# A change to a kernel

A Trainium2 kernel in raw Bass. Each change is traced through the code before it is run; then its result is given, and at the end why.

## The inputs

From the reference program:

~~~python
kernel_name = 'mk_macaron_d1_jaxref_r8_0da64a'
_drawn_inputs = setup_inputs
def setup_inputs(seed: int=0):
    np.random.seed(seed)
    _w = jnp.asarray
    def _L0_attn_setup():
        import jax, jax.numpy as jnp
        import numpy as np
        BATCH, SEQ, D_EMBED, N_HEADS, D_HEAD = (1, 256, 128, 16, 64)
        MASK_VAL = 10000000000.0
        key = jax.random.key(seed)
        ks = jax.random.split(key, 5)
        s = 1.0 / np.sqrt(D_EMBED).astype(np.float32)
        return {'x': jax.random.normal(ks[0], (BATCH, SEQ, D_EMBED), jnp.float32), 'W_Q': jax.random.normal(ks[1], (N_HEADS, D_HEAD, D_EMBED), jnp.float32) * s, 'W_K': jax.random.normal(ks[2], (N_HEADS, D_HEAD, D_EMBED), jnp.float32) * s, 'W_V': jax.random.normal(ks[3], (N_HEADS, D_HEAD, D_EMBED), jnp.float32) * s, 'W_O': jax.random.normal(ks[4], (N_HEADS, D_EMBED, D_HEAD), jnp.float32) * s}
    _L0_attn_in = _L0_attn_setup()
    def _L0_ffn_setup():
        import jax, jax.numpy as jnp
        import numpy as np
        NEG_INF = jnp.float32(-1000000000.0)
        def _router(x, Wr, br, top_k=2):
            logits = jnp.einsum('bsd,de->bse', x, Wr) + br
            _, top_idx = jax.lax.top_k(logits, top_k)
            num_experts = logits.shape[-1]
            mask = jnp.any(top_idx[..., None] == jnp.arange(num_experts), axis=-2)
            sparse_logits = jnp.where(mask, logits, NEG_INF)
            weights = jax.nn.softmax(sparse_logits, axis=-1)
            return (weights, top_idx, mask)
        key = jax.random.key(seed)
        ks = jax.random.split(key, 8)
        B, S, D, E, H = (4, 256, 128, 8, 512)
        sd = 1.0 / np.sqrt(D)
        sh = 1.0 / np.sqrt(H)
        x = jax.random.normal(ks[0], (B, S, D), dtype=jnp.float32)
        Wr = jax.random.normal(ks[1], (D, E), dtype=jnp.float32) * sd
        br = jnp.zeros((E,), dtype=jnp.float32)
        W1 = jax.random.normal(ks[2], (E, D, H), dtype=jnp.float32) * sd
        b1 = jnp.zeros((E, H), dtype=jnp.float32)
        W2 = jax.random.normal(ks[3], (E, H, D), dtype=jnp.float32) * sh
        b2 = jnp.zeros((E, D), dtype=jnp.float32)
        return {'x': x, 'Wr': Wr, 'br': br, 'W1': W1, 'b1': b1, 'W2': W2, 'b2': b2}
    _L0_ffn_in = _L0_ffn_setup()
    _d = {'L0_attn_x': _L0_attn_in['x'], 'L0_attn_W_Q': _L0_attn_in['W_Q'], 'L0_attn_W_K': _L0_attn_in['W_K'], 'L0_attn_W_V': _L0_attn_in['W_V'], 'L0_attn_W_O': _L0_attn_in['W_O'], 'L0_ffn_Wr': _L0_ffn_in['Wr'], 'L0_ffn_br': _L0_ffn_in['br'], 'L0_ffn_W1': _L0_ffn_in['W1'], 'L0_ffn_b1': _L0_ffn_in['b1'], 'L0_ffn_W2': _L0_ffn_in['W2'], 'L0_ffn_b2': _L0_ffn_in['b2']}
    _x0 = _d['L0_attn_x']
    _d['L0_attn_x'] = jax.random.normal(jax.random.fold_in(jax.random.key(seed), 1), (8, 512, 128), dtype=_x0.dtype)
    del _x0
    return _d
def setup_inputs(seed=0):
    import zlib
    import numpy as np
    out = dict(_drawn_inputs(seed))
    spreads = {'L0_ffn_br': (0.0, 0.1), 'L0_ffn_b1': (0.0, 0.1), 'L0_ffn_b2': (0.0, 0.1)}
    factors = {}
    for name, (base, spread) in spreads.items():
        noise = np.random.default_rng([zlib.crc32(name.encode()), seed]).standard_normal(out[name].shape)
        drawn = base * np.exp(spread * noise) if base else spread * noise
        out[name] = jnp.asarray(drawn.astype(out[name].dtype))
    for name, factor in factors.items():
        out[name] = (out[name] * factor).astype(out[name].dtype)
    return out
~~~

## The kernel

This version passes the check below. Parts that the changes do not touch are left out, as marked.

~~~python
import concourse.bass as bass
from concourse import mybir
from contextlib import ExitStack
def macaron_block_kernel(
    nc: bass.Bass,
    x: bass.AP,
    w_q: bass.AP,
    w_k: bass.AP,
    w_v: bass.AP,
    w_o: bass.AP,
    w_r: bass.AP,
    b_r: bass.AP,
    w_1: bass.AP,
    b_1: bass.AP,
    w_2: bass.AP,
    b_2: bass.AP,
    out: bass.AP,
):
    fp32 = mybir.dt.float32
    fp32r = mybir.dt.float32r
    bf16 = mybir.dt.bfloat16
    i32 = mybir.dt.int32
    ALU = mybir.AluOpType
    ACT = mybir.ActivationFunctionType
    AX = mybir.AxisListType
    P = 128
    BATCH, SEQ, D = x.shape
    HEADS, DH, _ = w_q.shape
    TOKENS = BATCH * SEQ
    TILES = TOKENS // P
    QT = SEQ // P
    PAIRS = HEADS // 2
    STEPS = BATCH * PAIRS
    EXPERTS, _, HIDDEN = w_1.shape
    CHUNKS = HIDDEN // P
    TOP = 2
    SCALE = float(DH) ** -0.5
    EPS = 1e-5
    MASKED = -1e10
    R = 2
    TS = R * P
    ROW = D + 16
    TOK, BEST, GATE1, STEP = range(D, D + 4)
    NT = (TOP * TOKENS + EXPERTS * (TS - 1)) // TS
    def full_tiles(batches):
        return -(-(TOP * batches * SEQ - EXPERTS * (TS - 1)) // TS)
    UNITS = [(0, range(0, 1)), (0, range(1, 3)), (0, range(3, 5)), (0, range(5, BATCH)), *((1, range(b, b + 1)) for b in range(BATCH))]
# ... lines 48 to 54 stand in the diff
        return max(TABLES[1][-1][0] + EXPERTS, (TOP * (b + 1) * SEQ + EXPERTS * (TS - 1)) // TS)
# ... lines 56 to 62 stand in the diff
    with ctx:
        def sb(name, shape, dt=fp32):
            return ctx.enter_context(nc.sbuf_tensor(name, shape, dt))
        def sem(name):
            return ctx.enter_context(nc.semaphore(name))
        ident = sb("ident", [P, P])
        causal = sb("causal", [P, SEQ])
        before_bf = sb("before_bf", [P, P], bf16)
        ones_bf = sb("ones_bf", [P, P], bf16)
        ones = sb("ones", [P, P])
        wq_hi, wk_hi, wv_hi = (sb(f"w{n}_hi", [D, PAIRS * P], fp32r) for n in "qkv")
        wq_lo, wk_lo, wv_lo = (sb(f"w{n}_lo", [D, PAIRS * P], fp32r) for n in "qkv")
        wo_t = sb("wo_t", [P, PAIRS * D])
        w2_sb = sb("w2_sb", [P, EXPERTS * CHUNKS * D])
        b1_t = sb("b1_t", [P, EXPERTS * CHUNKS])
        b2_bc = sb("b2_bc", [P, EXPERTS, D])
        wr_sb = sb("wr_sb", [D, EXPERTS])
        br_bc = sb("br_bc", [P, EXPERTS])
        xg = [sb(f"xg{i}", [P, R * ROW]) for i in range(XRING)]
        w1_raw = [sb(f"w1_raw{i}", [D, HIDDEN]) for i in range(WRING)]
        xr1 = [sb(f"xr1_{i}", [P, QT, ROW])[:, :, :] for i in range(2)]
        y_sb = [sb(f"y_sb{i}", [P, R, D]) for i in range(YRING)]
        class Lots:
            def __init__(self, name, columns):
                self.columns, self.used = columns, 0
                self.t = sb(name, [P, columns])
            def __call__(self, columns):
                self.used += columns
                assert self.used <= self.columns
                return self.t[:, self.used - columns:self.used]
        xs = sb("xs", [P, TILES, D])
        lot = Lots("arena", 11776)
        xr0 = lot(TILES * ROW).rearrange("p (t d) -> p t d", t=TILES)
        b2g = [[lot(R * D).rearrange("p (r d) -> p r d", r=R) for i in range(4)]]
        lot.used = 0
        b2g.append([lot(R * D).rearrange("p (r d) -> p r d", r=R) for i in range(4)])
        lot.used = 0
        P_COL = [0, P, 3 * P, 6 * P]
        PT_COL = [0, 4 * P, 7 * P, 9 * P]
        probs = [[lot(10 * P) for h in range(2)] for i in range(2)]
        probs_t = [lot(10 * P) for h in range(2)]
        v_sb = [lot(QT * 4 * P).rearrange("p (k m) -> p k m", k=QT) for i in range(2)]
        lot.used -= 2 * QT * 4 * P
        behind_h_t = lot.used + 2 * CHUNKS * TS
        h_t = [lot(CHUNKS * TS).rearrange("p (k m) -> p k m", k=CHUNKS) for i in range(2)]
        free = [*range(4 * R * D, behind_h_t - 2 * CHUNKS * TS, SEQ), *range(behind_h_t, lot.columns - SEQ + 1, SEQ)]
        ye = [[lot.t[:, free[TOP * b + k]:free[TOP * b + k] + SEQ].rearrange("p (t d) -> p t d", t=QT) for k in range(TOP)]
              for b in range(BATCH)]
        lot = Lots("arena2", 4 * PAIRS * D + P)
        wk_nat, wq_nat, wv_nat = (lot(PAIRS * D).rearrange("p (j e) -> p j e", j=PAIRS) for n in range(3))
        wo_nat = lot(HEADS * DH).rearrange("p (a h) -> p a h", a=HEADS)
        b1_nat = lot(P)[0:EXPERTS * CHUNKS, :]
        lot.used = 0
        inv_bc = [lot(SEQ).rearrange("p (q t) -> p q t", t=QT) for i in range(2)]
        z_sb = lot(SEQ)
        xa = [lot(SEQ).rearrange("p (t d) -> p t d", t=QT) for i in range(2)]
        xc = [lot(SEQ).rearrange("p (t d) -> p t d", t=QT) for i in range(2)]
        xn_hi = [sb(f"xn_hi{i}", [D, SEQ], fp32r) for i in range(2)]
        xn_lo = [sb(f"xn_lo{i}", [D, SEQ], fp32r) for i in range(2)]
        q_hi, q_lo, k_hi, k_lo = ([sb(f"{n}{i}", [P, SEQ], fp32r) for i in range(2)] for n in ("q_hi", "q_lo", "k_hi", "k_lo"))
# ... lines 123 to 146 left out
        next_row = [sb(f"next_row{f}", [P, EXPERTS]) for f in range(2)]
        reached = sb("reached", [P, EXPERTS])
# ... lines 149 to 194 left out
        psum = ctx.enter_context(nc.psum_tensor("psum", [P, 8, 512], fp32))
        bank = [psum[:, i, :] for i in range(8)]
# ... lines 197 to 220 left out
        there_ready = sem("there_ready")
        order_ps = sem("order_ps")
        hits_ready = sem("hits_ready")
        facts_ps = sem("facts_ps")
        tabled = sem("tabled")
# ... lines 226 to 281 left out
        def starts_table(f, n):
            return n in [n0 for n0, _, _ in TABLES[f]]
        def table_of(f, n):
            return [n0 <= n < n1 for n0, n1, _ in TABLES[f]].index(True)
        def tables(f, t):
            return f * len(TABLES[0]) + t + 1
# ... lines 288 to 303 left out
        RING_A, RING_B, RING_C, O_BANK = bank[4:8]
        Q_BANK, K_BANK = bank[2:4]
        XT_BANK, AUX = bank[2], bank[3]
        WT_BANKS = [bank[0], bank[1], bank[2]]
        H_BANKS = [(bank[0], bank[1]), (bank[4], bank[5])]
        Y_BANKS = [bank[6], bank[7]]
# ... lines 310 to 326 left out
        def _(sp):
# ... lines 328 to 349 left out
            def know(f, n):
                if starts_table(f, n):
                    sp.wait_ge(tabled, tables(f, table_of(f, n)))
                known[f, n] = number_of(mybir.EngineType.SP, row_i[f], n, SPARE), expert(mybir.EngineType.SP, f, n)
            def load_tile(f, n):
# ... lines 355 to 358 left out
                if f == 0 and 0 <= n - BLANK_AT < 4:
                    if n == BLANK_AT:
                        sp.wait_ge(tabled, tables(0, 2))
                    blank_ends(0, 2 * (n - BLANK_AT), 2)
                wait(sp, w1_lo_ready, c - WRING + 1)
                sp.dma_start(w1_raw[n % WRING][:, :], w_1[bass.ds(e, 1), :, :].rearrange("o d n -> (o d) n")).then_inc(w1_loaded[n % WRING], 16)
                if starts_table(f, n):
                    t = table_of(f, n)
                    if t == len(TABLES[f]) - 1:
# ... lines 368 to 370 left out
                    if f == 0:
                        puts = TOP * QT * TABLES[f][t][2].stop
                        for j in range(UNDERWAY):
                            sp.wait_ge(x_lane[j], 16 * len(range(j, puts, UNDERWAY)))
                    else:
                        for b in TABLES[f][t][2]:
# ... lines 377 to 418 left out
        def _(pool):
# ... lines 420 to 440 left out
            for f in range(2):
                pool.iota(next_row[f][:, :], pattern=[[REGION, EXPERTS]], base=0, channel_multiplier=0,
# ... lines 443 to 527 left out
        def _(act):
# ... lines 529 to 548 left out
            def prepare_bias():
                act.wait_ge(bias_ps, 1)
                act.activation(b1_t[:, :], bank[5][:, 0:EXPERTS * CHUNKS], ACT.Copy).then_inc(bias_ready, 1)
# ... lines 552 to 564 left out
            def relu(f, n):
                c = f * NT + n
                if starts_table(f, n):
                    act.wait_ge(tabled, tables(f, table_of(f, n)))
# ... lines 569 to 577 left out
            def experts(f):
                for n in range(f, NT):
                    turning = n + 1 in TURNS[f]
# ... lines 581 to 586 left out
                    if n + 2 < NT and n + 2 not in TURNS[f]:
                        high_w(f, n + 2)
                    if f == 1 and n == 4:
                        take_rows(15, AUX)
# ... lines 591 to 658 left out
            for u in range(U1):
                for g in UNITS[u][1]:
                    take_rows(g, bank[6 + g % 2])
# ... lines 662 to 681 left out
        def _(dve):
# ... lines 683 to 689 left out
            def go_on(work, steps=1):
                for n, _ in enumerate(work):
                    if n + 1 == steps:
                        return
            def finish(work):
                for _ in work:
                    pass
# ... lines 697 to 778 left out
            def place_rows(u, source):
                f = UNITS[u][0]
                w = width(u)
                rows = rows_of(u)
                ahead = next_row[f][:, :]
                dve.wait_ge(places_ps, u + 1)
                dve.wait_ge(chain, chained[0])
                link(dve.tensor_tensor(place[:, 0:w, :], source[:, 0:w * EXPERTS].rearrange("p (t e) -> p t e", e=EXPERTS),
                                       per_expert(ahead, u), ALU.add))
                dve.tensor_tensor(ahead, ahead, source[:, w * EXPERTS:(w + 1) * EXPERTS], ALU.add).then_inc(places_taken, 1)
                dve.wait_ge(places_taken, u + 1)
                yield
                if f == 1 and u + 1 < len(UNITS):
                    link(dve.tensor_tensor(own_row[:, :], own[:, :], ahead, ALU.mult))
                    yield
                    link(dve.tensor_reduce(own_end[:, :], own_row[:, :], AX.X, ALU.add))
                    yield
                    link(dve.scalar_tensor_tensor(out=batches_ahead[:, :], in0=own_end[:, :], scalar=begins[:, 0:1],
                                                  in1=batches_ahead[:, :], op0=ALU.is_le, op1=ALU.add))
                    yield
                both = [P, TOP, w, EXPERTS]
                link(dve.tensor_tensor(at[:, :, 0:w, :], hot[:, :, 0:w, :],
                                       place[:, 0:w, :].rearrange("p (o t) e -> p o t e", o=1).broadcast_to(both), ALU.mult))
                yield
                link(dve.tensor_reduce(at_row[:, :, 0:w], at[:, :, 0:w, :], AX.X, ALU.add))
                yield
                dve.wait_ge(exp_delta, u + 1)
                link(dve.tensor_scalar(gate0[:, 0:w], e_delta[:, 0:w], 1.0, 2.0, ALU.add, ALU.mult))
                yield
                link(dve.reciprocal(gate0[:, 0:w], gate0[:, 0:w]))
                yield
                link(dve.tensor_tensor(rows[:, :, GATE1], gate0[:, 0:w], e_delta[:, 0:w], ALU.mult))
                yield
                link(dve.tensor_tensor(rows[:, :, STEP], gate0[:, 0:w], rows[:, :, GATE1], ALU.subtract))
                yield
                dve.tensor_copy(slot[f][:, :, unit_tiles(u)], at_row[:, :, 0:w]).then_inc(routed, 1)
                yield
            def seek_tiles(f, t, ahead):
                last = t == len(TABLES[f]) - 1
                link(dve.tensor_tensor(own_row[:, :], own[:, :], ahead[:, :], ALU.mult))
                yield
                link(dve.tensor_reduce(own_end[:, :], own_row[:, :], AX.X, ALU.add))
                yield
                link(dve.tensor_tensor(facts[:, 2:3], own_end[:, :], begins[:, :], ALU.subtract))
                yield
                if f == 0:
                    dve.scalar_tensor_tensor(out=there_bf[:, :], in0=facts[:, 2:3], scalar=1.0 if last else float(TS), in1=todo[f][:, :],
                                             op0=ALU.is_ge, op1=ALU.mult).then_inc(there_ready, 1)
                else:
                    link(dve.scalar_tensor_tensor(out=key[:, :], in0=batches_ahead[:, :], scalar=float(P), in1=number_f[:, :],
                                                  op0=ALU.mult, op1=ALU.add))
                    yield
                    dve.tensor_scalar(key_diag[:, :], ident[:, :], key[:, 0:1], None, ALU.mult).then_inc(key_ready, 1)
                    yield
                link(dve.scalar_tensor_tensor(out=there[:, :], in0=facts[:, 2:3], scalar=1.0 if last else float(TS), in1=todo[f][:, :],
                                              op0=ALU.is_ge, op1=ALU.mult))
                yield
                link(dve.tensor_scalar(facts_there[:, :], facts[:, :], there[:, 0:1], None, ALU.mult))
                if last:
                    dve.tensor_copy(end_i[f][:, :], ahead[:, :])
                yield
# ... lines 840 to 844 left out
            def order_tiles(f, t, source):
                n0, n1, _ = TABLES[f][t]
                w = n1 - n0
                dve.wait_ge(order_ps, tables(f, t))
                link(dve.tensor_copy(chosen[:, :], source[:, 0:1]))
                yield
                for i in range(3):
                    ins = dve.tensor_scalar(hits[:, i, 0:w], tile_no[:, 0:w], chosen[:, 0:1], facts_there[:, i:i + 1],
                                            ALU.is_equal, ALU.mult)
                ins.then_inc(hits_ready, 1)
                yield
                if t + 1 < len(TABLES[f]):
                    link(dve.scalar_tensor_tensor(out=chosen[:, :], in0=chosen[:, :], scalar=float(w), in1=there[:, :],
                                                  op0=ALU.is_lt, op1=ALU.mult))
                    yield
                    link(dve.tensor_tensor(todo[f][:, :], todo[f][:, :], chosen[:, :], ALU.subtract))
                    yield
            def write_table(f, t, source):
                n0, n1, _ = TABLES[f][t]
                cols = slice(n0, n1)
                fact = [source[:, 8 + i * NT:8 + i * NT + n1 - n0] for i in range(3)]
                dve.wait_ge(facts_ps, tables(f, t))
                dve.tensor_scalar(row_i[f][:, cols], fact[0], float(SPARE), None, ALU.add)
                if f == 0:
                    dve.tensor_scalar(row_f[:, cols], fact[0], float(SPARE), None, ALU.add)
                link(dve.tensor_copy(key_n[f][:, cols], fact[1]))
                yield
                if f == 0:
                    dve.scalar_tensor_tensor(out=to_result[:, cols], in0=tile_no[:, cols], scalar=float(TS), in1=row_f[:, cols],
                                             op0=ALU.mult, op1=ALU.subtract)
                dve.tensor_copy(rem[f][:, cols], fact[2])
                link(dve.tensor_scalar(e_i[f][:, cols], key_n[f][:, cols], -1.0, float(EXPERTS), ALU.mult, ALU.add))
                yield
                dve.tensor_scalar(e_i[f][:, cols], e_i[f][:, cols], float(EXPERTS - 1), None, ALU.min).then_inc(tabled, 1)
                yield
# ... lines 880 to 907 left out
                                         in1=hi[:, cols].bitcast(fp32), op0=ALU.mult, op1=ALU.subtract,
                                         ).then_inc(wt_lo_ready, 1)
            b2_done = {}
            def low_w(f, n):
                c = f * NT + n
                dve.wait_ge(w1_hi_ready, c + 1)
                dve.tensor_tensor(w1_lo[n % 2][:, :], w1_raw[n % WRING][:, :], w1_hi[n % 2][:, :].bitcast(fp32),
                                  ALU.subtract).then_inc(w1_lo_ready, 1)
            def low_x(f, n):
                c = f * NT + n
                dve.wait_ge(xg_hi_ready, c + 1)
                dve.tensor_tensor(xg_lo[n % 2][:, :], XT_BANK[:, 0:TS], xg_hi[n % 2][:, :].bitcast(fp32),
                                  ALU.subtract).then_inc(xg_lo_ready, 1)
            def take_row(f, n):
                c = f * NT + n
                if starts_table(f, n):
                    dve.wait_ge(tabled, tables(f, table_of(f, n)))
                e = expert(mybir.EngineType.DVE, f, n)
                row = xg[n % XRING][:, :].rearrange("p (r d) -> p r d", r=R)
                if f == 0 and n >= YRING:
                    dve.wait_ge(y_stored[n % YRING], stored(n - YRING))
                if f == 1 and n < YRING:
                    dve.wait_ge(y_stored[n % YRING], stored(last_in_place(n % YRING, NT)))
                if f == 1 and n >= YRING:
                    dve.wait_ge(y_put[n % YRING], R * stored(n - YRING))
                dve.wait_ge(xg_loaded[n % XRING], 16 * (c // XRING + 1))
                if f == 1:
                    dve.scalar_tensor_tensor(out=late[:, :], in0=slot_no[:, :], scalar=rem[f][:, n:n + 1], in1=behind[:, n, :],
                                             op0=ALU.is_ge, op1=ALU.mult)
                link(dve.scalar_tensor_tensor(out=share[:, :], in0=row[:, :, BEST], scalar=key_n[f][:, n:n + 1],
                                              in1=row[:, :, STEP], op0=ALU.is_equal, op1=ALU.mult))
                ins = dve.tensor_tensor(gate[n % 4][:, :], share[:, :], row[:, :, GATE1], ALU.add)
                if f == 0:
                    ins.then_inc(row_taken, 1)
                    dve.wait_ge(row_taken, c + 1)
                else:
                    link(dve.scalar_tensor_tensor(out=kind[:, :], in0=row[:, :, BEST], scalar=key_n[f][:, n:n + 1],
                                                  in1=late[:, :], op0=ALU.not_equal, op1=ALU.add))
                    dve.scalar_tensor_tensor(out=y_tok[n % YRING][:, :], in0=kind[:, :], scalar=float(TOKENS),
                                             in1=row[:, :, TOK].bitcast(i32), op0=ALU.mult, op1=ALU.add).then_inc(row_taken, 1)
                for r in range(R):
                    ins = dve.tensor_scalar(b2g[f][n % 4][:, r, :], b2_bc[:, bass.ds(e, 1), :].rearrange("p o d -> p (o d)"),
                                            gate[n % 4][:, r:r + 1], None, ALU.mult)
                b2_done[f, n] = mark(ins)
            def take_y(f, n):
                c = f * NT + n
                dve.wait_ge(y_ps, c + 1)
                dve.wait_ge(chain, b2_done[f, n])
                for r in range(R):
                    ins = dve.scalar_tensor_tensor(out=y_sb[n % YRING][:, r, :], in0=Y_BANKS[n % 2][:, r * D:(r + 1) * D],
                                                   scalar=gate[n % 4][:, r:r + 1], in1=b2g[f][n % 4][:, r, :],
                                                   op0=ALU.mult, op1=ALU.add)
                ins.then_inc(y_ready, 1)
            def split_for_attention(b):
                dve.wait_ge(xn_hi_ready, b + 1)
                dve.tensor_tensor(xn_lo[b % 2][:, :], RING_A, xn_hi[b % 2][:, :].bitcast(fp32),
                                  ALU.subtract).then_inc(xn_lo_ready, 1)
            def experts(f):
                if f == 0:
# ... lines 967 to 974 stand in the diff
                for n in range(f, NT):
                    turning = n + 1 in TURNS[f]
                    pace = 1 if f == 0 and n < NT - 5 else 3
                    combining = f == 1 and n >= COMBINE_AT
                    if not combining:
                        go_on(work, pace)
                    if n >= 2 and n not in TURNS[f]:
                        take_y(f, n - 2)
                    if turning:
# ... lines 984 to 995 stand in the diff
                        finish(work)
                    if f == 0 and n == NT - 4:
                        work = first_norm()
                    if f == 1 and n == 2:
                        finish(order_tiles(1, 1, AUX[:, P:]))
                    if f == 1 and n == 3:
                        finish(write_table(1, 1, AUX[:, 2 * P:]))
                        finish(work)
                    if f == 1 and n == 6:
                        take_logits(U1 + 7, AUX)
                        work = choose(U1 + 7)
                    if f == 1 and n == 8:
                        finish(work)
                    if f == 1 and n == 9:
                        work = place_rows(U1 + 7, AUX)
                    if f == 1 and n == 10:
                        finish(work)
                        work = seek_tiles(1, 2, next_row[1])
                    if f == 1 and n == 11:
                        finish(work)
                    if f == 1 and n == 12:
                        finish(compare_tiles(2, AUX))
                    if f == 1 and n == 13:
                        finish(order_tiles(1, 2, AUX[:, P:]))
                    if f == 1 and n == 14:
                        finish(write_table(1, 2, AUX[:, 2 * P:]))
                    if f == 1 and n == COMBINE_AT:
                        work = chain_of(combine(0), combine(1))
                    if turning:
# ... lines 1025 to 1031 stand in the diff
                        go_on(work, pace)
                    if n + 2 < NT and n + 2 not in TURNS[f]:
                        low_w(f, n + 2)
                take_y(f, NT - 2)
                finish(work)
                if f == 0:
                    split_for_attention(0)
                take_y(f, NT - 1)
            def split_q(i):
                dve.wait_ge(q_hi_ready, i + 1)
                dve.tensor_tensor(q_lo[i % 2][:, :], Q_BANK, q_hi[i % 2][:, :].bitcast(fp32), ALU.subtract).then_inc(qk_lo_ready, 1)
            def split_k(i):
                dve.wait_ge(k_hi_ready, i + 1)
                dve.tensor_tensor(k_lo[i % 2][:, :], K_BANK, k_hi[i % 2][:, :].bitcast(fp32), ALU.subtract).then_inc(qk_lo_ready, 1)
            def maxima(i, use, tiles):
                dve.wait_ge(s_ps, S_USES * i + use + 1)
                wait(dve, exp_done, S_USES * (i - 1))
                wait(dve, pt_ps, PT_USES * (i - 1))
                for t in tiles:
                    for h in range(2):
                        ins = dve.tensor_tensor_reduce(out=prob_tile(i, h, t), in0=score_tile(t)[:, h, :], in1=causal[:, SEQ - (t + 1) * P:SEQ],
                                                       scale=-1.0, scalar=-2.0 * MASKED, op0=ALU.add, op1=ALU.min,
                                                       accum_out=neg_max[i % 2][:, h, t:t + 1])
                ins.then_inc(max_ready, 1)
            def invert(i):
                dve.wait_ge(exp_done, S_USES * (i + 1))
                wait(dve, inv_stored, 16 * (i - 1))
                dve.reciprocal(inv_sum[i % 2][:, :, :], row_sum[i % 2][:, :, :]).then_inc(inv_ready, 1)
            def transposed(i, h):
                dve.wait_ge(pt_ps, PT_USES * i + 3 * h + 2)
                wait(dve, z_ps, i)
                dve.tensor_copy(probs_t[h][:, 4 * P:8 * P], RING_B).then_inc(pt_dve, 1)
            def divide_by_sums(i):
                dve.wait_ge(z_ps, i + 1)
                dve.wait_ge(inv_loaded[i % 2], 32 * (i // 2 + 1))
                wait(dve, o_ps, i)
                dve.tensor_tensor(z_sb.rearrange("p (t q) -> p t q", t=QT), RING_C.rearrange("p (t q) -> p t q", t=QT),
                                  inv_bc[i % 2].rearrange("p q t -> p t q"), ALU.mult).then_inc(z_ready, 1)
            def batch_of(b):
                return xs[:, b * QT:(b + 1) * QT, :]
            def add_out(b):
                dve.wait_ge(o_ps, PAIRS * (b + 1))
                dve.tensor_tensor(batch_of(b), O_BANK.rearrange("p (t d) -> p t d", t=QT), batch_of(b), ALU.add).then_inc(o_added, 1)
                dve.wait_ge(o_added, b + 1)
            def second_rows(b, col):
                if b >= 2:
                    dve.wait_ge(x_put[b - 2], SCATTERED)
                yield from normalise(batch_of(b), xr1[b % 2], col, xr_ready)
            def combine(b):
                for k in range(TOP):
                    dve.wait_ge(ye_loaded[b], 16 * TOP)
                    ins = dve.tensor_tensor(batch_of(b), batch_of(b), ye[b][k], ALU.add)
                    if k + 1 < TOP:
                        link(ins)
                    else:
                        ins.then_inc(combined, 1)
                    yield
            def last_unit():
                b = BATCH - 1
                yield from measure(batch_of(b), 0)
# ... lines 1092 to 1115 left out
            def attention():
                split_q(0)
                split_k(0)
                work = iter(())
                for i in range(STEPS):
# ... lines 1121 to 1128 left out
                    if s == 1:
                        if b > 0:
                            add_out(b - 1)
                        else:
                            work = next_measures(0)
                        if b == BATCH - 1:
                            work = chain_of(work, seek_tiles(1, 0, next_row[1]))
                        work = chain_of(work, norms(b))
                    go_on(work, 4)
# ... lines 1138 to 1140 left out
                    go_on(work, 2)
# ... lines 1142 to 1144 left out
                    if s == 0 and b > 0:
                        work = next_measures(b)
                        if b >= 2:
                            work = chain_of(place_rows(U1 + b - 2, RING_A), work)
                    if b > 0 and s == route_step(b) + 1:
                        finish(work)
                        take_logits(U1 + b - 1, RING_A)
                        work = choose(U1 + b - 1)
                    if b == BATCH - 1 and s == KEY_STEP:
                        finish(compare_tiles(0, RING_A))
                    if b == BATCH - 1 and s == ORDER_STEP:
                        finish(order_tiles(1, 0, RING_A))
                    if b == BATCH - 1 and s == LIST_STEP:
                        finish(write_table(1, 0, RING_A[:, P:]))
                    if i == STEPS - 1:
                        low_w(1, 0)
                        low_x(1, 0)
                        work = place_rows(U1 + BATCH - 2, RING_A)
                    go_on(work, 5)
                    if i > 0:
                        divide_by_sums(i - 1)
                    if s == route_step(b) + 2:
                        finish(work)
                invert(STEPS - 1)
                finish(work)
                finish(seek_tiles(1, 1, next_row[1]))
                transposed(STEPS - 1, 0)
                transposed(STEPS - 1, 1)
                take_row(1, 0)
# ... lines 1174 to 1176 left out
                finish(compare_tiles(1, AUX))
                take_row(1, 1)
# ... lines 1179 to 1200 left out
            for u in range(2):
                finish(unit_measures(u))
                finish(unit_moments(u))
            dve.wait_ge(router_w_loaded, 48)
            dve.wait_ge(const_ready, 2)
            for u in range(U1):
                take_logits(u, bank[5])
                finish(choose(u))
                if u + 2 < U1:
                    finish(unit_measures(u + 2))
                if u + 1 < U1:
                    finish(place_rows(u, bank[4]))
                if u + 2 < U1:
                    finish(unit_moments(u + 2))
                if u == 1:
                    name_tiles()
                    dve.wait_ge(const_ready, 3)
                    finish(seek_tiles(0, 0, next_row[0]))
                    finish(order_tiles(0, 0, bank[3]))
                    finish(write_table(0, 0, bank[3]))
                if u == 2:
                    link(dve.tensor_copy(reached[:, :], next_row[0][:, :]))
# ... lines 1223 to 1230 left out
            for b in range(2, BATCH):
                finish(combine(b))
        @block.tensor
        def _(pe):
# ... lines 1235 to 1260 left out
            def order_tiles(f, t, dst):
                pe.wait_ge(there_ready, tables(f, t))
                ahead, of = (later_bf[:, :], ones_bf[:, 0:1]) if f else (before_bf[:, :], there_bf[:, :])
                pe.matmul(dst[:, 0:1], ahead, of, start=True, stop=True).then_inc(order_ps, 1)
            def list_tiles(f, t, dst):
                pe.wait_ge(hits_ready, tables(f, t))
                pe.matmul(dst[:, 8:8 + 3 * NT], ones[:, :], hits[:, :, :].rearrange("p i n -> p (i n)"), start=True, stop=True).then_inc(facts_ps, 1)
            def prepare_bias():
                rows = EXPERTS * CHUNKS
                pe.transpose(bank[5][:, 0:rows], b1_nat, ident[0:rows, 0:rows]).then_inc(bias_ps, 1)
# ... lines 1271 to 1281 left out
                pe.matmul(dst, hi, moving_lo, start=False, stop=False)
                return pe.matmul(dst, hi, moving_hi, start=False, stop=True)
            def transpose_x(f, n):
                c = f * NT + n
                pe.wait_ge(xg_loaded[n % XRING], 16 * (c // XRING + 1))
                wait(pe, xg_lo_ready, c)
                for r in range(R):
                    ins = pe.transpose(XT_BANK[:, r * P:(r + 1) * P], xg[n % XRING][:, r * ROW:r * ROW + D], ident[:, :])
                ins.then_inc(xgt_ps, 1)
            def up(f, n):
                c = f * NT + n
                pe.wait_ge(xg_lo_ready, c + 1)
                pe.wait_ge(w1_lo_ready, c + 1)
                wait(pe, h_ready, 2 * (c - 1))
                for k in range(CHUNKS):
                    cols = slice(k * P, (k + 1) * P)
                    ins = split_matmul(H_BANKS[n % 2][k // 2][:, k % 2 * TS:(k % 2 + 1) * TS],
                                       w1_hi[n % 2][:, cols], w1_lo[n % 2][:, cols], xg_hi[n % 2][:, :], xg_lo[n % 2][:, :])
                    if k % 2 == 1:
                        ins.then_inc(up_ps, 1)
            def down(f, n):
                e = known[f, n]
                c = f * NT + n
                pe.wait_ge(h_ready, 2 * (c + 1))
                wait(pe, y_ready, c - 1)
                for r in range(R):
                    for k in range(CHUNKS):
                        ins = pe.matmul(Y_BANKS[n % 2][:, r * D:(r + 1) * D], h_t[n % 2][:, k, r * P:(r + 1) * P],
                                        w2_sb[:, bass.ds(e * (CHUNKS * D) + k * D, D)],
                                        start=(k == 0), stop=(k == CHUNKS - 1))
                ins.then_inc(y_ps, 1)
            known = {}
            def know(f, n):
                if starts_table(f, n):
                    pe.wait_ge(tabled, tables(f, table_of(f, n)))
                known[f, n] = expert(mybir.EngineType.PE, f, n)
            def turn_for_attention(b):
                pe.wait_ge(xa_ready, b + 1)
                for t in range(QT):
                    ins = pe.transpose(RING_A[:, t * P:(t + 1) * P], xa[b % 2][:, t, :], ident[:, :])
                ins.then_inc(xat_ps, 1)
            def experts(f):
                if f == 0:
                    transpose_x(f, 0)
                    know(f, 0)
                for n in range(f, NT):
                    turning = n + 1 in TURNS[f]
                    if not turning and n + 1 < NT:
                        transpose_x(f, n + 1)
                    if f == 0 and n == 1:
                        pe.wait_ge(places_taken, U1)
                    up(f, n)
                    if f == 1 and n == 1:
                        project_out(STEPS - 1)
                    if f == 1 and n == 2:
                        pe.wait_ge(o_added, BATCH)
                    if n >= 1:
                        down(f, n - 1)
                    if turning:
# ... lines 1341 to 1350 stand in the diff
                        list_tiles(1, 1, AUX[:, 2 * P:])
                    if f == 1 and n == 4:
                        pe.wait_ge(tabled, tables(1, 1))
                        transpose_rows(15, rows_of(U1 + 7), AUX)
                    if f == 1 and n == 5:
                        logits(15, AUX, 0)
                    if f == 1 and n == 8:
                        pe.wait_ge(logits_taken, U1 + 8)
                        count(U1 + 7, AUX)
                    if f == 1 and n == 11:
                        spread_keys(2, AUX)
                    if f == 1 and n == 12:
                        order_tiles(1, 2, AUX[:, P:])
                    if f == 1 and n == 13:
                        list_tiles(1, 2, AUX[:, 2 * P:])
                if f == 0:
                    turn_for_attention(0)
                down(f, NT - 1)
            def project_qk(i):
                b = i // PAIRS
                pair = pair_cols(i)
                if i % PAIRS == 0:
                    pe.wait_ge(xn_lo_ready, b + 1)
                split_matmul(Q_BANK, wq_hi[:, pair], wq_lo[:, pair], xn_hi[b % 2][:, :], xn_lo[b % 2][:, :]).then_inc(qk_ps, 1)
                split_matmul(K_BANK, wk_hi[:, pair], wk_lo[:, pair], xn_hi[b % 2][:, :], xn_lo[b % 2][:, :]).then_inc(qk_ps, 1)
            def project_v(c, ring):
                first = c // V_PAIRS * V_PAIRS
                b = first // PAIRS
                if c % PAIRS == 0:
                    pe.wait_ge(xn_lo_ready, b + 1)
                rows = slice(c % QT * P, (c % QT + 1) * P)
                cols = slice(pair_cols(first).start, pair_cols(first).start + V_PAIRS * P)
                split_matmul(ring, xn_hi[b % 2][:, rows], xn_lo[b % 2][:, rows], wv_hi[:, cols], wv_lo[:, cols]).then_inc(v_ps, 1)
            def scores(i, t):
                tile = slice(t * P, (t + 1) * P)
                for n, (k, q) in enumerate(((k_lo, q_hi), (k_hi, q_lo), (k_hi, q_hi))):
                    k, q = k[i % 2], q[i % 2]
                    for h in range(2):
                        m = slice(h * DH, (h + 1) * DH)
                        ins = pe.matmul(score_tile(t)[:, h, :], k[m, tile], q[m, 0:(t + 1) * P], start=(n == 0), stop=(n == 2))
                return ins
            def transposes(i, h):
                src = probs[i % 2][h]
                def square(k, t):
                    return src[:, P_COL[t] + k * P:P_COL[t] + (k + 1) * P]
                wait(pe, pt_act, PT_ACT * i + 1 if h else 0)
                for t in range(QT):
                    ins = pe.transpose(RING_A[:, t * P:(t + 1) * P], square(0, t), ident[:, :])
                ins.then_inc(pt_ps, 1)
                wait(pe, pt_dve, PT_DVE * i + 1 if h else 0)
                for n, (k, t) in enumerate(((1, 1), (1, 2), (1, 3), (2, 2))):
                    ins = pe.transpose(RING_B[:, n * P:(n + 1) * P], square(k, t), ident[:, :])
                ins.then_inc(pt_ps, 1)
                wait(pe, pt_act, PT_ACT * i + 2 if h else 0)
                for n, (k, t) in enumerate(((2, 3), (3, 3))):
                    ins = pe.transpose(RING_C[:, n * P:(n + 1) * P], square(k, t), ident[:, :])
                ins.then_inc(pt_ps, 1)
            def attend(i):
                pe.wait_ge(v_ready, QT * (i // V_PAIRS + 1))
# ... lines 1410 to 1425 left out
            def attention():
                def ring_a_taken(i):
# ... lines 1428 to 1436 left out
                    if b == BATCH - 1 and s == KEY_STEP:
                        pe.wait_ge(there_ready, tables(1, 0))
                    if b == BATCH - 1 and s == ORDER_STEP:
                        pe.wait_ge(hits_ready, tables(1, 0))
                    if b == BATCH - 1 and s == LIST_STEP:
                        pe.wait_ge(tabled, tables(1, 0))
# ... lines 1443 to 1447 left out
                for i in range(STEPS):
# ... lines 1449 to 1486 left out
                    if b == BATCH - 1 and s == ORDER_STEP:
                        order_tiles(1, 0, RING_A)
                    if b == BATCH - 1 and s == LIST_STEP:
                        list_tiles(1, 0, RING_A[:, P:])
# ... lines 1491 to 1503 left out
                spread_keys(1, AUX)
# ... lines 1505 to 1510 left out
            for u in range(U1):
                batches = UNITS[u][1]
                for n, g in enumerate(batches):
                    wait(pe, xt_taken, g - 1)
                    transpose_rows(g, xr0[:, g * QT:(g + 1) * QT, :], bank[6 + g % 2])
                    if n == 0 and u > 0:
                        pe.wait_ge(logits_taken, u)
                    if n == (1 if u == U1 - 1 else 0) and u > 0:
                        wait(pe, places_taken, u - 1)
                        count(u - 1, bank[4])
                    if n > 0:
                        logits(g - 1, bank[5], (n - 1) * QT * EXPERTS)
                logits(batches[-1], bank[5], (len(batches) - 1) * QT * EXPERTS)
                if u == 2:
                    for n in range(3):
                        prepare_weights(n)
                    order_tiles(0, 0, bank[3])
                    list_tiles(0, 0, bank[3])
# ... lines 1529 to 1533 left out
            count(U1 - 1, bank[4])
# ... lines 1535 to 1561 left out
~~~

## The check

Each version is built for the chip and then run in the instruction-level simulator with its race detector on. The run must end, and the outputs must be finite and agree with the reference within bounds. A version can fail by a data race, a semaphore race, a deadlock, NaN or inf, wrong values, a read of memory that it has not written, or a refusal by the build. The simulator fills memory that was never written with NaN and refuses most reads of bytes that still belong to an earlier tile.

## Change 1, to the kernel above

~~~diff
--- before.py
+++ after.py
@@ -48,7 +48,7 @@
     U1 = 4
     TABLES = [[(0, full_tiles(3), range(0, 3)), (full_tiles(3), full_tiles(5), range(3, 5)), (full_tiles(5), NT, range(5, BATCH))],
               [(0, full_tiles(6), range(0, 6)), (full_tiles(6), full_tiles(7), range(6, 7)), (full_tiles(7), NT, range(7, BATCH))]]
-    TURNS = [(TABLES[0][1][0], TABLES[0][2][0]), ()]
+    TURNS = [(TABLES[0][2][0],), ()]
     FIRST_DONE = TABLES[0][2][0] + 2 * EXPERTS
     assert SEQ == 2 * TS and FIRST_DONE < NT
     def done_after(b):
@@ -56,7 +56,7 @@
     XRING, WRING, YRING = 3, 3, 16
     BEHIND = 5
     UNDERWAY = 8
-    BLANK_AT = 8
+    BLANK_AT = 9
     FETCH_AT, COMBINE_AT = 34, 35
     assert NT % XRING == 0
     ctx = ExitStack()
@@ -967,8 +967,6 @@
                     work = iter(())
                     low_w(f, 0)
                     low_x(f, 0)
-                    finish(place_rows(U1 - 1, bank[4]))
-                    take_row(f, 0)
                     low_w(f, 1)
                 else:
                     work = last_unit()
@@ -984,12 +982,10 @@
                         take_y(f, n - 1)
                     if not combining:
                         go_on(work, pace)
-                    if f == 0 and n in (0, 3):
-                        finish(seek_tiles(0, 1, reached[:, :]) if n == 0 else seek_tiles(0, 2, next_row[0]))
-                    if f == 0 and n in (1, 4):
-                        finish(order_tiles(0, 1 + n // 3, AUX))
-                    if f == 0 and n in (2, 5):
-                        finish(write_table(0, 1 + n // 3, AUX))
+                    if f == 0 and n in (2, 4):
+                        finish(order_tiles(0, n // 2, AUX))
+                    if f == 0 and n in (3, 5):
+                        finish(write_table(0, n // 2, AUX))
                     if f == 0 and n == 6:
                         work = find_all()
                     if f == 0 and n == NT - 5:
@@ -1025,7 +1021,16 @@
                         low_w(f, n + 1)
                     if n + 1 < NT:
                         low_x(f, n + 1)
+                        if f == 0 and n == 0:
+                            work = place_rows(U1 - 1, bank[4])
+                            go_on(work)
+                            take_row(f, 0)
                         take_row(f, n + 1)
+                    if f == 0 and n == 0:
+                        finish(work)
+                        finish(seek_tiles(0, 1, reached[:, :]))
+                    if f == 0 and n == 2:
+                        finish(seek_tiles(0, 2, next_row[0]))
                     if combining:
                         go_on(work)
                     elif pace > 1:
@@ -1341,10 +1346,10 @@
                         transpose_x(f, n + 1)
                     if n + 1 < NT:
                         know(f, n + 1)
-                    if f == 0 and n in (0, 3):
-                        order_tiles(0, 1 + n // 3, AUX)
-                    if f == 0 and n in (1, 4):
-                        list_tiles(0, 1 + n // 3, AUX)
+                    if f == 0 and n in (1, 3):
+                        order_tiles(0, 1 + n // 2, AUX)
+                    if f == 0 and n in (2, 4):
+                        list_tiles(0, n // 2, AUX)
                     if f == 1 and n == 1:
                         order_tiles(1, 1, AUX[:, P:])
                     if f == 1 and n == 2:
~~~

### Trace

1. The hunks, in order.
 - `TURNS[0]` loses `TABLES[0][1][0]`, so one tile no longer counts as turning.
 - `BLANK_AT` goes from 8 to 9 (SP, `blank_ends`, the `tabled` wait).
 - DVE `experts(0)` no longer finishes `place_rows(U1 - 1, bank[4])` and `take_row(0, 0)` before the loop.
 - DVE `order_tiles` moves to n = 2, 4 and `write_table` to n = 3, 5. Both use AUX (bank 3), `order_ps`, `hits_ready`, `facts_ps` and `tabled`.
 - DVE at n = 0 runs the first step of `place_rows`, then `take_row(0, 0)`, `take_row(0, 1)`, the rest, and `seek_tiles(0, 1, reached)`. At the end of n = 2 it runs `seek_tiles(0, 2, next_row[0])`, which raises `there_ready`.
 - PE `order_tiles` moves to n = 1, 3 and `list_tiles` to n = 2, 4, both into AUX.

2. Constants. TOKENS = 4096 and TS = 256, so NT = (8192 + 2040) // 256 = 39. `full_tiles(3)` = ceil(1032/256) = 5 and `full_tiles(5)` = ceil(3080/256) = 13. The first-pass tables are (0,5), (5,13), (13,39). `TURNS[0]` was (5, 13) and is now (13,), so only n = 12 turns.

3. Do the table indices match on both engines? PE order at n = 1 gives 1 + 0 = 1, and at n = 3 gives 1 + 1 = 2; PE list at n = 2 and 4 gives 1 and 2. DVE order at n = 2 and 4 gives 1 and 2; DVE write at n = 3 and 5 gives 3//2 = 1 and 5//2 = 2. Each table is sought, ordered, listed and written once. The indices agree.

4. Is tile 5 known in time without a turn? `tabled` reaches 2 in DVE n = 3. SP loads tile 5 after that value. DVE reaches `low_w(0, 5)` at the end of n = 3, after its own `write_table(0, 1)`; `low_x(5)` and `take_row(5)` come at n = 4; PE `know(0, 5)` is at n = 4. Each wait is met by an earlier DVE instruction, so no cycle appears. Table 2 is written at n = 5, long before tile 13.

5. Does `BLANK_AT = 9` hold up SP? `load_tile(0, 9)` waits for `tabled` 3, given in DVE n = 5. DVE needs w1 of tile 7 by then, and tiles 7 and 8 load without this wait. The four blank loads are now 9 to 12, before tile 13. This closes.

6. Does moving `place_rows(3)` race bank 4 or hang? Its first step waits `places_ps` 4, reads bank 4 twice and raises `places_taken` to 4. PE waits `pe.wait_ge(places_taken, U1)` at n = 1 before `up(0, 1)`, whose banks are 4 and 5; `up(0, 0)` writes banks 0 and 1. DVE runs `low_x(1)` first, which needs the tile 1 transpose, and PE issues that at n = 0 ahead of `up(0, 0)`. That transpose waits only for `low_x(0)`. No cycle here.

7. Is `place_rows` correct when `take_row` comes between its steps? After `go_on(work)` the generator stays suspended and `finish(work)` resumes it. `take_row` writes `share`, `gate`, `b2g`; the remainder uses `at`, `at_row`, `gate0`. These are separate names. `place` was linked and `places_taken` waited for. Table 0 covers batches 0 to 2, routed by units 0 to 2, so the later routing of unit 3 does not starve tiles 0 and 1.

8. Does `seek_tiles(0, 2)` overwrite state still needed by table 1? At DVE n = 2 `order_tiles(0, 1)` first uses `chosen`, `facts_there` and `there`, updates `todo`, and only then does the seek at the end of n = 2 rewrite them. PE has read the old `there_bf`, since DVE waited `order_ps` 2. `hits` is rewritten at n = 4, after `facts_ps` 2 was waited for at n = 3. `next_row[0]` has had unit 3 added at n = 0. SBUF state holds.

9. Who shares bank 3 now? DVE `write_table(0, 1, AUX)` at n = 3 waits `facts_ps` 2 and reads `source[:, 8 + i * NT:...]`, columns 8 onward. PE `order_tiles(0, 2, AUX)` at n = 3 runs `pe.wait_ge(there_ready, tables(f, t))`, value 0 + 2 + 1 = 3, then writes `dst[:, 0:1]`. The third `there_ready` increment is in `seek_tiles(0, 2)`, at the end of DVE n = 2, ahead of the reads at n = 3. In the old order the seek for table 2 followed `write_table(0, 1)`, so the same wait covered those reads. Is there another guard?

10. The other PE waits before that matmul. `transpose_x(0, 4)` waits `xg_lo_ready` 4, raised by `low_x(3)` in DVE n = 2. `up(0, 3)` waits `w1_lo_ready` 4, raised by `low_w(3)` in DVE n = 1. `down(0, 2)` waits `y_ready` 1 from `take_y(0)` in DVE n = 2, and `h_ready` 6 from ACT's relu of tile 2. `know(0, 4)` has no table wait, because 4 does not start a table. None reaches DVE n = 3. ACT's relu waits `tabled` only at tile 5; its remaining lines and SP's loop are left out, and no printed line there carries `tabled` 2 to tile 4.

11. The columns differ, 0 against 8 onward, so values would not mix. The Trainium skill's PSUM page states, however, that a TensorE write and a VectorE read in one bank and quadrant collide even at disjoint columns, and that guarding must go by bank. Both accesses span all 128 partitions.

12. Can they meet in time? After `low_x(3)` DVE still has `take_row(3)`, the seek, `low_w(4)`, `take_y(1)` and then the reads; PE over the same stretch has `up(3)` and `down(2)`. Those lengths are comparable and nothing forces the DVE reads first. PE's later `list_tiles(0, 2)` waits `hits_ready` 3 from DVE n = 4, so that one is ordered; only the order matmul is loose.

13. Weighing: indices, table timing, bank 4 and SBUF state close. The unordered pair is the PE write of AUX by `order_tiles(0, 2)` against the DVE reads of AUX in `write_table(0, 1)`, a PSUM bank conflict. No printed wait closes it, and values would otherwise come out right. The forecast is a data race report; the remaining doubt is whether a left-out line orders them or disjoint columns escape detection.

Verdict before the run: it fails with a data race (chance of passing: 27 in 100).

### Result

The version failed with a data race.

~~~text
PsumBankConflict: PSUM bank conflict (core 0): DVE READ(psum) and the earlier PE WRITE(psum) both use PSUM bank 3, partitions 0-31, and nothing orders them: the earlier instruction is PE instruction #248 and engine DVE is only synchronized with PE instructions through #225.
Prior Instruction I-14667 :  PE Matmult wait:S[there_ready]>=3 out=[dt.float32@psum_set+1536:[[4096, 128], [1, 1]]] in=[dt.bfloat16@there_bf_set:[[1, 128], [1, 1]], dt.bfloat16@before_bf_set:[[128, 128], [1, 128]]] start_tensor_calc=True stop_tensor_calc=True tile_size=(128, 128) tile_position=(0, 0)  update:S[order_ps]++1
Current Instruction I-8908 : DVE TensorScalarPtr wait:S[facts_ps]>=2 out=[dt.int32@row_i0_set+5:[[39, 128], [1, 8]]] in=[dt.float32@psum_set+1544:[[4096, 128], [1, 8]], 34816] op0=AluOpType.add reverse0=False op1=AluOpType.bypass reverse1=False apply_transpose=False is_tensor_scalar_addr=False is_scalar_tensor_tensor=False is_tensor_tensor_scan=False negate_second_output=False 
~~~

## Trying a fix

Step 9 found it. PE instruction #248, waiting only for `there_ready` 3, writes bank 3; the DVE `row_i` read waits for `facts_ps` 2, and DVE is synchronized through PE #225 only. The write must wait for `tabled` 2, raised after all `write_table(0, 1)` reads.

~~~diff
--- before.py
+++ after.py
@@ -1348,4 +1348,5 @@
                         know(f, n + 1)
                     if f == 0 and n in (1, 3):
+                        pe.wait_ge(tabled, tables(0, n // 2))
                         order_tiles(0, 1 + n // 2, AUX)
                     if f == 0 and n in (2, 4):
~~~

The wait takes `tabled` 1 at n = 1 and 2 at n = 3, so the next order matmul follows every AUX read of the preceding table. At n = 3 DVE needs `facts_ps` 2 and `y_ps` 2, both given by PE at n = 2, so no cycle appears among printed lines. The seek may stay early. The remaining risk is a fault in SP, Pool or ACT lines left out that the first report hid. Chance of passing: 84 in 100.

The patched version passed the check.

The pass confirms that waiting for `tabled` before the order matmul closes the bank 3 race and ends without a deadlock; the patched version was not run on a chip. It cures the fault and keeps the whole change. It gives up the overlap of PE's work from that matmul on with DVE up to the end of `write_table(0, 1)`. The wait at n = 1 adds no order, since `know(0, 0)` already waited for `tabled` 1.

## Why change 1 failed

The deciding rule is in the Trainium skill's PSUM page: PSUM is guarded by bank and quadrant, not by address. In the passing kernel `write_table(0, 1)` ran at DVE n = 2 and the seek for table 2 at n = 3, so the third `there_ready` increment followed the reads. By that page an overlap on a chip raises `PSUM_COLLISION`, and readers mostly get wrong data (not run).

The trace in hindsight. Steps 9 to 11 decided it.

False statements:
- Step 5, "DVE needs w1 of tile 7 by then": before `write_table(0, 2)` at n = 5 the last is `low_w(0, 6)`.
- Step 6, "waits only for `low_x(0)`": `transpose_x` also waits for `xg_loaded`.
- Step 7, "routed by units 0 to 2": batches 0 to 2 belong to units 0 and 1.
- Step 8, "rewrite them": of the four names the seek rewrites only `facts_there` and `there`; it only reads `todo` and does not touch `chosen`.
- Step 10, "waits `tabled` only at tile 5": in the first pass `relu` waits at tiles 0, 5 and 13.

None changes the finding. Step 10 left ACT and SP lines open; the result settles that they do not order this pair, and that disjoint columns do not escape the check. The patched version bears out step 13: with this one pair ordered, the check passes.

To carry over. When a producer step that raises a semaphore is moved ahead of its engine's accesses to a PSUM bank, check whether another engine's access that waits for that semaphore relied on it to follow those accesses, counting by PSUM bank and quadrant rather than by column.
